# A change to a kernel

A Trainium2 kernel in raw Bass. Each change is traced through the code before it is run; then its result is given, and at the end why.

## The inputs

From the reference program:

~~~python
kernel_name = 'mk_hybrid_d1_jaxref_r8_079c1e'
~~~

The reference program's inputs, by name, type and shape:

~~~text
L0_attn_a_x: float32 [16, 512, 128]
L0_attn_a_norm_w: float32 [128]
L0_attn_a_in_proj_w: float32 [512, 128]
L0_attn_a_conv_w: float32 [256, 4]
L0_attn_a_conv_b: float32 [256]
L0_attn_a_x_proj_w: float32 [40, 256]
L0_attn_a_dt_w: float32 [256, 8]
L0_attn_a_dt_b: float32 [256]
L0_attn_a_A_log: float32 [256, 16]
L0_attn_a_Dp: float32 [256]
L0_attn_a_out_proj_w: float32 [128, 256]
L0_attn_a_ff_w1: float32 [128, 128]
L0_attn_a_ff_b1: float32 [128]
L0_attn_a_ff_w2: float32 [128, 128]
L0_attn_a_ff_b2: float32 [128]
L0_attn_a_ff_ln_w: float32 [128]
L0_attn_a_ff_ln_b: float32 [128]
L0_attn_b_W_in: float32 [128, 128]
L0_attn_b_b_in: float32 [128]
L0_attn_b_B_mat: float32 [128, 16]
L0_attn_b_C_mat: float32 [16, 128]
L0_attn_b_W_B: float32 [128, 128]
L0_attn_b_b_B: float32 [128]
L0_attn_b_W_D: float32 [128, 128]
L0_attn_b_b_D: float32 [128]
L0_attn_b_W_out: float32 [128, 128]
L0_attn_b_b_out: float32 [128]
L0_attn_b_W_ig: float32 [128, 16]
L0_attn_b_b_ig: float32 [16]
L0_attn_b_W_fg: float32 [128, 16]
L0_attn_b_b_fg: float32 [16]
L0_attn_b_gamma: float32 [128]
L0_attn_b_beta: float32 [128]
L0_ffn_w_q: float32 [128, 1024]
L0_ffn_keys: float32 [8, 32, 2, 64]
L0_ffn_w_down: float32 [8192, 128]
L0_ffn_w_up: float32 [8192, 128]
~~~

## The kernel

This version passes the check below. Parts that the changes do not touch are left out, as marked.

~~~python
from contextlib import ExitStack
import concourse.bass as bass
from concourse import mybir
ALU = mybir.AluOpType
ACT = mybir.ActivationFunctionType
F32 = mybir.dt.float32
BF16 = mybir.dt.bfloat16
I32 = mybir.dt.int32
U32 = mybir.dt.uint32
AX_X = mybir.AxisListType.X
P = 128
NB, T = 16, 512
NT = T // P
DI = 256
NH = DI // P
NS = 16
NK = 4
DR = 8
HEADS, KEYS, DK = 8, 32, 64
GR = 2 * HEADS
SIM = GR * KEYS
EPS = 1e-5
EXP_AND_LN = "natural_log_exp_and_others"
GELU_AND_TANH = "gelu_and_others"
SILU = "silu_and_others"
SIGMOID = "sigmoid_and_others"
BC = 2 * NS
PART = (0, 64, 96)
DT0 = 32
IG, FG, BX = 0, 32, 64
NDA = 4
NBC = 3
NP = 4
NCR = 1
BUFFER = [n % NP for n in range(NS)]
HALF = NT // 2
SPREAD = [(0, 0)] + [x for n in range(NS) for x in ((0, n + 1), (1, n)) if x[1] < NS]
LEAD = 3
PRE, CORE, POST = "pre", "core", "post"
OFFSET = {PRE: 1, CORE: 0, POST: -1}
DEPTH = 4
LAST_ITERATION = NB - 1 + DEPTH
LOOP_FROM, LOOP_TO = 5, 15
TURN = 4 * NS
TAPS_SLOT = 5
SLOTS = {
# ... lines 47 to 52 left out
    "pe_out": (POST, (0,)),
    "pe_ff1": (POST, (0,)),
    "pe_ff2": (POST, (5,)),
    "pe_ln_a": (POST, (10,)),
    "pe_turn_e1": (POST, (24,)),
    "pe_sim_e1": (POST, (30, 35, 43, 45)),
    "pe_flip_e1": (POST, (40, 49)),
    "pe_code_e1": (POST, (40, 50)),
    "pe_sum_e1": (POST, (89, 97)),
    "pe_turn_b": (POST, (118,)),
    "pe_xp": (POST, (118,)),
    "pe_gate": (POST, (119,)),
    "pe_y": (POST, (125,)),
    "pe_z": (POST, (138,)),
    "pe_ln_c": (POST, (139,)),
    "pe_turn_e2": (POST, (174,)),
    "pe_sim_e2": (POST, (175, 177, 182, 183)),
    "pe_flip_e2": (POST, (179, 185)),
    "pe_code_e2": (POST, (181, 190)),
    "pe_sum_e2": (POST, (245, 247)),
    "act_rstd_x": (PRE, (0,)),
    "act_rms_x": (PRE, (3,)),
    "act_keep_x": (PRE, (37,)),
    "act_norm_x": (PRE, (8,)),
# ... lines 77 to 85 left out
    "act_out": (POST, (1,)),
    "act_gelu": (POST, (7,)),
    "act_rstd_a": (POST, (8,)),
    "act_rstd_e1": (POST, (18,)),
    "act_norm_e1": (POST, (23,)),
    "act_turn_e1": (POST, (25,)),
    "act_flip_e1": (POST, (43, 49)),
    "act_gelu_e1": (POST, (74, 78)),
    "act_scale_e1": (POST, (76, 85, 87, 92)),
    "act_out_e1": (POST, (92, 101)),
    "act_rstd_b": (POST, (109,)),
    "act_norm_b": (POST, (112,)),
    "act_turn_b": (POST, (123,)),
    "act_xp": (POST, (124,)),
    "act_gate": (POST, (126,)),
    "act_tanh": (POST, (138,)),
    "act_rstd_c": (POST, (139,)),
    "act_rstd_e2": (POST, (157,)),
    "act_norm_e2": (POST, (173,)),
    "act_turn_e2": (POST, (175,)),
    "act_flip_e2": (POST, (180, 190)),
    "act_gelu_e2": (POST, (230, 240)),
    "act_scale_e2": (POST, (243, 246, 246, 247)),
    "act_out_e2": (POST, (250, 252)),
    "dve_stats_x": (PRE, (0,)),
    "dve_square_x": (PRE, (5,)),
    "dve_shift_x": (PRE, (9,)),
# ... lines 113 to 129 left out
    "pool_delta": (PRE, (63,)),
    "pool_x1": (POST, (11,)),
    "pool_x3": (POST, (140,)),
    "pool_fetch_e1": (POST, (56, 58, 63, 66)),
    "pool_fetch_e2": (POST, (205, 222, 223, 234)),
    "sp_xres": (POST, (26,)),
    "sp_store": (POST, (220,)),
}
LAST_SLOTS = {
    "pe_out": (POST, (0,)),
    "pe_ff1": (POST, (0,)),
    "pe_ff2": (POST, (0,)),
    "pe_ln_a": (POST, (9,)),
    "pe_turn_e1": (POST, (22,)),
    "pe_sim_e1": (POST, (22, 25, 31, 36)),
    "pe_flip_e1": (POST, (25, 42)),
    "pe_code_e1": (POST, (26, 48)),
    "pe_sum_e1": (POST, (83, 90)),
    "pe_turn_b": (POST, (116,)),
    "pe_xp": (POST, (121,)),
    "pe_gate": (POST, (124,)),
    "pe_y": (POST, (124,)),
    "pe_z": (POST, (144,)),
    "pe_ln_c": (POST, (147,)),
    "pe_turn_e2": (POST, (173,)),
    "pe_sim_e2": (POST, (175, 179, 182, 186)),
    "pe_flip_e2": (POST, (179, 189)),
    "pe_code_e2": (POST, (181, 190)),
    "pe_sum_e2": (POST, (248, 254)),
    "act_out": (POST, (0,)),
    "act_gelu": (POST, (0,)),
    "act_rstd_a": (POST, (3,)),
    "act_rstd_e1": (POST, (11,)),
    "act_norm_e1": (POST, (23,)),
    "act_turn_e1": (POST, (23,)),
    "act_flip_e1": (POST, (33, 47)),
    "act_gelu_e1": (POST, (76, 79)),
    "act_scale_e1": (POST, (82, 86, 89, 96)),
    "act_out_e1": (POST, (97, 102)),
    "act_rstd_b": (POST, (111,)),
    "act_norm_b": (POST, (113,)),
    "act_turn_b": (POST, (122,)),
    "act_xp": (POST, (124,)),
    "act_gate": (POST, (125,)),
    "act_tanh": (POST, (128,)),
    "act_rstd_c": (POST, (144,)),
    "act_rstd_e2": (POST, (151,)),
    "act_norm_e2": (POST, (169,)),
    "act_turn_e2": (POST, (172,)),
    "act_flip_e2": (POST, (184, 189)),
    "act_gelu_e2": (POST, (218, 250)),
    "act_scale_e2": (POST, (230, 248, 251, 251)),
    "act_out_e2": (POST, (253, 255)),
    "dve_x1": (POST, (6,)),
    "dve_stats_e1": (POST, (10,)),
    "dve_shift_e1": (POST, (20,)),
# ... lines 186 to 204 left out
POOL_STATES = (1, 9, 11)
DVE_STATES = tuple(n for n in range(NS) if n not in POOL_STATES)
def offset(phase, slot):
    return OFFSET[phase] - slot // TURN
def due(stage, i, q, slot):
    phase, slots = SLOTS[stage]
    last = isinstance(i, int) and i >= NB and stage in LAST_SLOTS
    for k, own in enumerate(slots):
        new = LAST_SLOTS[stage][1][k] if last else own
        both = last and i == NB and new // TURN < own // TURN
        for x in (own, new) if both else (new,):
            o = offset(phase, x)
            assert -DEPTH <= o <= OFFSET[phase] and new // TURN <= own // TURN
            if x % TURN == slot and (not isinstance(i, int) or 0 <= i + o < NB):
                yield i + o, (q + o) % 2, k
def at(b, per, k=0):
    return b * per + (k + 1)
def later(b):
    return not (isinstance(b, int) and b == 0)
def second(b):
    return not (isinstance(b, int) and b < 2)
def phases(i):
    return {p for p, o in OFFSET.items() if p != POST and 0 <= i + o < NB}
def run_pipeline(eng, iteration):
    iteration(-1, 1, phases(-1))
    for i in range(LOOP_FROM):
        iteration(i, i % 2, phases(i))
    every = {PRE, CORE}
    with eng.Fori(LOOP_FROM, LOOP_TO - 1, 2) as i:
        iteration(i, LOOP_FROM % 2, every)
        iteration(i + 1, 1 - LOOP_FROM % 2, every)
    for i in range(LOOP_TO, LAST_ITERATION + 1):
        iteration(i, i % 2, phases(i))
def build(nc, A):
    with ExitStack() as ctx:
        def sb(name, shape, dt=F32):
            return ctx.enter_context(nc.sbuf_tensor(name, shape, dt))
        def sem(name):
            return ctx.enter_context(nc.semaphore(name))
# ... lines 244 to 262 left out
        ident16 = sb("ident16", [P, P], BF16)
# ... lines 264 to 306 left out
        class Experts:
            def __init__(self, n):
# ... lines 309 to 327 left out
                self.normed = sem(f"e{n}_normed")
                self.turned = sem(f"e{n}_turned")
                self.turned_sb = sem(f"e{n}_turned_sb")
                self.sim = sem(f"e{n}_sim")
                self.topped = sem(f"e{n}_topped")
                self.masked = sem(f"e{n}_masked")
                self.flipped = sem(f"e{n}_flipped")
                self.flipped_sb = sem(f"e{n}_flipped_sb")
                self.coded = sem(f"e{n}_coded")
                self.picks = sem(f"e{n}_picks")
                self.indexed = sem(f"e{n}_indexed")
                self.opened = sem(f"e{n}_opened")
                self.fetched = [sem(f"e{n}_fetched{t}") for t in range(NT)]
                self.dotted = sem(f"e{n}_dotted")
# ... lines 342 to 346 left out
        e1, e2 = Experts(1), Experts(2)
        bcast = [ctx.enter_context(nc.psum_tensor(f"bcast{k}", [P, 1, T], F32)) for k in range(NBC)]
        ysum = ctx.enter_context(nc.psum_tensor("ysum", [P, NH, T], F32))
        bank = [ctx.enter_context(nc.psum_tensor(f"bank{k}", [P, T], F32)) for k in range(3)]
# ... lines 351 to 442 left out
        def everywhere(row):
            return row.partition_broadcast(P)
# ... lines 445 to 464 left out
        FIRST = len(first_loads) + len(first_padded)
        LOADS = len(loads)
        with nc.Block() as setup:
            @setup.sync
            def _(sp):
                sp.dma_start(x_in[:], A["x"][0]).then_inc(x_loaded, 16)
                for dst, src in first_loads[1::2]:
                    sp.dma_start(dst, src).then_inc(first_in, 16)
                sp.wait_ge(cleared, 1)
                for dst, src in first_padded[1::2]:
                    sp.dma_start(dst, src).then_inc(first_in, 16)
            @setup.gpsimd
            def _(pool):
                pool.memset(ident[:], 0.0).then_inc(made, 1)
                pool.wait_ge(made, 1)
                pool.affine_select(out=ident[:], in_=ident[:], compare_op=ALU.not_equal, fill=1.0, base=0,
                                   pattern=[[-1, P]], channel_multiplier=1).then_inc(made, 1)
                pool.iota(powers_i, pattern=[[2 * KEYS, P // KEYS]], base=127 + 2 * KEYS - 2,
                          channel_multiplier=-2).then_inc(made, 1)
                pool.wait_ge(made, 3)
                pool.tensor_scalar(out=powers_i, in0=powers_i, scalar1=0.0, scalar2=254.0, op0=ALU.max,
                                   op1=ALU.min).then_inc(made, 1)
                pool.wait_ge(made, 4)
                pool.tensor_scalar(out=powers_i, in0=powers_i, scalar1=float(1 << 23), scalar2=None,
                                   op0=ALU.mult).then_inc(made, 1)
                pool.wait_ge(made, 5)
                pool.affine_select(out=powers_f, in_=powers_f, compare_op=ALU.is_ge, fill=0.0, base=0,
                                   pattern=[[-KEYS, P // KEYS]], channel_multiplier=1).then_inc(made, 1)
                pool.wait_ge(made, 6)
                pool.affine_select(out=powers_f, in_=powers_f, compare_op=ALU.is_ge, fill=0.0, base=KEYS - 1,
                                   pattern=[[KEYS, P // KEYS]], channel_multiplier=-1).then_inc(made, 1)
            @setup.vector
            def _(dve):
                for tile in (w_xproj, w_dt, w_gate, w_c):
                    nc.vector.memset(tile[:], 0.0)
                nc.vector.memset(b_gate[:], 0.0).then_inc(cleared, 1)
                for tile in (xrT, split[0], split[1], dbl, gates):
                    nc.vector.memset(tile[:], 0.0)
                nc.vector.memset(dA[:, :, :, 0:1], 0.0)
                nc.vector.memset(eps[:], EPS)
                dve.wait_ge(made, 7)
                nc.vector.tensor_copy(powers[:], powers_f)
                nc.vector.tensor_copy(ident16[:], ident[:])
                nc.vector.tensor_scalar(minus[:], ident[:], -1.0, None, ALU.mult)
                dve.wait_ge(cleared, 1)
                nc.vector.tensor_tensor(pick[:], ident[:, 0:BC], ident[:, PART[1]:PART[1] + BC],
                                        ALU.add).then_inc(cleared, 1)
                dve.wait_ge(cleared, 2)
                nc.vector.tensor_tensor(pick[:], pick[:], ident[:, PART[2]:PART[2] + BC], ALU.add)
            @setup.scalar
            def _(act):
                for dst, src in first_loads[0::2]:
                    act.dma_start(dst, src).then_inc(first_in, 16)
                act.wait_ge(cleared, 1)
                for dst, src in first_padded[0::2]:
                    act.dma_start(dst, src).then_inc(first_in, 16)
        def multiplied(c, n):
            if n in POOL_STATES:
                return pool_read, at(c, len(POOL_STATES), POOL_STATES.index(n))
            return read_out, at(c, len(DVE_STATES), DVE_STATES.index(n))
        def spread_used(c, k):
            w, n = SPREAD[k]
            if w == 0:
                return fed, at(c, NS, n)
            if n in POOL_STATES:
                return c_kept, at(c, len(POOL_STATES), POOL_STATES.index(n))
            return multiplied(c, n)
        block = ctx.enter_context(nc.Block())
        @block.sync
        def _(sp):
            def iteration(i, q, has):
                if isinstance(i, int) and i == -1:
                    for dst, src in loads:
                        sp.dma_start(dst, src).then_inc(weights_in, 16)
                b = {p: i + o for p, o in OFFSET.items()}
                if PRE in has:
                    n = b[PRE]
                    if later(n):
                        sp.wait_ge(p_normed, at(n - 1, 1))
                        sp.wait_ge(p_kept, at(n - 1, 1))
                    if later(n):
                        sp.dma_start(x_in[:], A["x"][n]).then_inc(x_loaded, 16)
                for slot in range(TURN):
                    for m, r, _ in due("sp_xres", i, q, slot):
                        if later(m):
                            sp.wait_ge(x1_done, at(m - 1, 1))
                        sp.dma_start(x_res[:].rearrange("p (a d) -> p a d", a=NT),
                                     A["x"][m]).then_inc(xres_loaded, 16)
                    for m, r, _ in due("sp_store", i, q, slot):
                        sp.wait_ge(e2.added, at(m, 2, 1))
                        sp.dma_start(A["y"][m], x3[r][:]).then_inc(stored, 16)
            run_pipeline(sp, iteration)
            sp.wait_ge(stored, 16 * NB)
        @block.tensor
        def _(pe):
            busy, half_done = {}, set()
            def claim(k, i):
                assert k not in half_done
                if k in busy:
                    s, per, nth, off = busy[k]
                    pe.wait_ge(s, at(i + off, per, nth))
            def fill(k, i, m, stage, step, s, per, nth=0):
                phase, slots = SLOTS[stage]
                busy[k] = (s, per, nth, m - i if isinstance(i, int) else offset(phase, slots[step]))
            def turn(k, src, s):
                for t in range(NT):
                    mm = nc.tensor.transpose(bank[k][:, t * P:(t + 1) * P], src[:, t, :], ident[:])
                mm.then_inc(s, 1)
            def token_major(k, src, weight, rest_of, centring, s):
                for t in range(NT):
                    tok = slice(t * P, (t + 1) * P)
                    nc.tensor.matmul(bank[k][:, tok], src[:, tok], weight[:], start=True, stop=False,
                                     skip_group_check=True)
                    mm = nc.tensor.matmul(bank[k][:, tok], rest_of[:, tok], centring[:], start=False,
                                          stop=True, skip_group_check=True)
                mm.then_inc(s, 1)
            def experts_sim(e, k, i, m, stage, t):
                claim(k, i)
                if t == 0:
                    pe.wait_ge(e.turned_sb, at(m, 1))
                nc.tensor.matmul(bank[k][:], e.xnT[:, t * P:(t + 1) * P], w_sim[:], start=True,
                                 stop=True).then_inc(e.sim, 1)
                fill(k, i, m, stage, t, e.masked, NT, t)
            def experts_flip(e, k, i, m, stage, half):
                claim(k, i)
                pe.wait_ge(e.masked, at(m, NT, (half + 1) * HALF - 1))
                flat = bank[k][:].bitcast(BF16)
                for t in range(HALF):
                    for c in range(SIM // P):
                        mm = nc.tensor.transpose(flat[:, t * SIM + c * P:t * SIM + (c + 1) * P],
                                                 e.mask[:, t, c * P:(c + 1) * P], ident16[:])
                mm.then_inc(e.flipped, 1)
                fill(k, i, m, stage, half, e.flipped_sb, 2, half)
            def experts_code(e, k, i, m, stage, half):
                claim(k, i)
                pe.wait_ge(e.flipped_sb, at(m, 2, half))
                for t in range(HALF):
                    for c in range(SIM // P):
                        at_g = t * GR + c * (P // KEYS)
                        mm = nc.tensor.matmul(bank[k][:, at_g:at_g + P // KEYS], e.flip[:, t, c * P:(c + 1) * P],
                                              powers[:], start=True, stop=True, skip_group_check=True)
                mm.then_inc(e.coded, 1)
                fill(k, i, m, stage, half, e.indexed, 2, half)
            def experts_sum(e, k, i, m, stage, half, residual):
                tiles = slice(half * HALF, (half + 1) * HALF)
                total = bank[k][:].rearrange("p (t d) -> p t d", t=NT)[:, tiles, :]
# ... lines 611 to 615 left out
                nc.tensor.matmul(total, ident[:], residual[:, tiles, :], start=True, stop=False,
                                 skip_group_check=True)
                pe.wait_ge(e.scaled, at(m, NT, (half + 1) * HALF - 1))
                for h in range(HEADS):
                    mm = nc.tensor.matmul(total, ident[:], e.rows[:, tiles, h, P:2 * P], start=False,
                                          stop=(h == HEADS - 1), skip_group_check=True)
                mm.then_inc(e.summed, 1)
                if half == 1:
                    half_done.remove(k)
# ... lines 625 to 638 left out
            def iteration(i, q, has):
# ... lines 640 to 645 left out
                def spread(c, part, k):
                    w, n = SPREAD[k]
                    if k == 0:
                        pe.wait_ge(split_done, at(c, 1))
                    if k >= NBC:
                        pe.wait_ge(*spread_used(c, k - NBC))
                    elif later(c):
                        pe.wait_ge(*spread_used(c - 1, max(x for x in range(2 * NS) if x % NBC == k)))
                    r = w * NS + n
                    nc.tensor.matmul(bcast[k % NBC][:, 0, :], pick[:, r:r + 1].to_broadcast([P, P]), part[:],
                                     start=True, stop=True).then_inc((b_spread, c_spread)[w], 1)
                for slot in range(TURN):
# ... lines 658 to 660 left out
                    if CORE in has and part == 0:
# ... lines 662 to 666 left out
                        for k in [n - 1] * (n > 0) + [n] * (n == NS - 1):
                            pe.wait_ge(*multiplied(c, k))
                            for j in range(NH):
                                mm = nc.tensor.matmul(ysum[:, j, :], ident[:], hp[:, BUFFER[k], j, :],
                                                      start=(k == 0), stop=(k == NS - 1))
                            mm.then_inc(y_sum, 1)
                    for m, r, _ in due("pe_skip", i, q, slot):
                        pe.wait_ge(skip_scaled, at(m, 1))
                        for j in range(NH):
                            nc.tensor.matmul(ysum[:, j, :], ident[:], ucs[r][:, j, :], start=False, stop=False)
                    for m, r, k in due("pe_sim_e2", i, q, slot):
                        experts_sim(e2, 0, i, m, "pe_sim_e2", k)
                    for m, r, k in due("pe_flip_e2", i, q, slot):
                        experts_flip(e2, 0, i, m, "pe_flip_e2", k)
                    for m, r, k in due("pe_code_e2", i, q, slot):
                        experts_code(e2, 0, i, m, "pe_code_e2", k)
                    for m, r, _ in due("pe_turn_x", i, q, slot):
                        claim(0, i)
                        pe.wait_ge(p_normed, at(m, 1))
                        turn(0, xr, p_turned)
                        fill(0, i, m, "pe_turn_x", 0, p_turned_sb, 1)
                    for m, r, k in due("pe_conv", i, q, slot):
# ... lines 689 to 696 left out
                        else:
                            mm = nc.tensor.matmul(bank[0][:], w_res[:, (k - NH) * P:(k - NH + 1) * P],
                                                  xrT[:, NK - 1:NK - 1 + T], start=True, stop=True)
                        mm.then_inc(conv_mm, 1)
                        fill(0, i, m, "pe_conv", k, conv_sb, 2 * NH, k)
                    for m, r, _ in due("pe_xproj", i, q, slot):
                        claim(0, i)
                        pe.wait_ge(silu_done, at(m, 1))
                        for j in range(NH):
                            mm = nc.tensor.matmul(bank[0][:], w_xproj[:, j, :], ucs[r][:, j, :],
                                                  start=(j == 0), stop=(j == NH - 1))
                        mm.then_inc(dbl_mm, 1)
                        fill(0, i, m, "pe_xproj", 0, dbl_sb, 1)
                    for m, r, k in due("pe_rest", i, q, slot):
# ... lines 711 to 721 left out
                    for m, r, _ in due("pe_turn_e2", i, q, slot):
                        claim(0, i)
                        pe.wait_ge(e2.normed, at(m, 1))
                        turn(0, e2.xn, e2.turned)
                        fill(0, i, m, "pe_turn_e2", 0, e2.turned_sb, 1)
# ... lines 727 to 731 left out
                    for m, r, _ in due("pe_out", i, q, slot):
# ... lines 733 to 738 left out
                        for t in range(NT):
                            mm = nc.tensor.matmul(bank[1][:, t * P:(t + 1) * P], xn0[r][:, t, :], ident[:],
                                                  start=False, stop=True, skip_group_check=True)
                        mm.then_inc(a_out, 1)
                        fill(1, i, m, "pe_out", 0, a_out_sb, 1)
                    for m, r, _ in due("pe_ff1", i, q, slot):
                        claim(1, i)
                        pe.wait_ge(a_out_sb, at(m, 1))
                        nc.tensor.matmul(bank[1][:], w_ff1[:], outT[:], start=True, stop=True).then_inc(a_h1, 1)
                        fill(1, i, m, "pe_ff1", 0, a_h1_sb, 1)
                    for m, r, _ in due("pe_ff2", i, q, slot):
# ... lines 750 to 758 left out
                        claim(1, i)
                        pe.wait_ge(e1.normed, at(m, 1))
                        turn(1, e1.xn, e1.turned)
                        fill(1, i, m, "pe_turn_e1", 0, e1.turned_sb, 1)
                    for m, r, k in due("pe_sim_e1", i, q, slot):
                        experts_sim(e1, 1, i, m, "pe_sim_e1", k)
                    for m, r, k in due("pe_flip_e1", i, q, slot):
                        experts_flip(e1, 1, i, m, "pe_flip_e1", k)
                    for m, r, k in due("pe_code_e1", i, q, slot):
                        experts_code(e1, 1, i, m, "pe_code_e1", k)
                    for m, r, _ in due("pe_z", i, q, slot):
                        claim(2, i)
                        pe.wait_ge(b_y_sb, at(m, 1))
                        token_major(2, xnbT, w_y, xpT, centre, b_z)
# ... lines 773 to 784 left out
                    for m, r, _ in due("pe_xp", i, q, slot):
                        claim(2, i)
                        pe.wait_ge(b_turned_sb, at(m, 1))
                        nc.tensor.matmul(bank[2][:], w_xp[:], xnbT[:], start=True, stop=True).then_inc(b_xp_mm, 1)
                        fill(2, i, m, "pe_xp", 0, b_xp_sb, 1)
                    for m, r, _ in due("pe_gate", i, q, slot):
                        claim(2, i)
                        pe.wait_ge(b_xp_sb, at(m, 1))
                        nc.tensor.matmul(bank[2][:], w_gate[:], xpT[:], start=True, stop=True).then_inc(b_gate_mm, 1)
                        fill(2, i, m, "pe_gate", 0, b_fed, 1)
                    for m, r, _ in due("pe_y", i, q, slot):
                        claim(2, i)
                        nc.tensor.matmul(bank[2][:], w_d[:], xpT[:], start=True, stop=False)
                        pe.wait_ge(b_scanned, at(m, 1))
                        nc.tensor.matmul(bank[2][:], w_c[:], gates[:], start=False, stop=True).then_inc(b_y_mm, 1)
                        fill(2, i, m, "pe_y", 0, b_y_sb, 1)
                    for m, r, k in due("pe_sum_e2", i, q, slot):
# ... lines 802 to 804 left out
        def _(act):
            table = [None]
            def needs(name):
                if table[0] != name:
                    act.preload_act_table_set(name)
                    table[0] = name
            def inverse_root(var, ln, out, logged, ln_at, done, scale=1.0):
                nc.scalar.activation(ln[:], var, ACT.Ln, bias=eps[:, 0:1], scale=scale).then_inc(logged, 1)
                act.wait_ge(logged, ln_at)
                nc.scalar.activation(out[:], ln[:], ACT.Exp, scale=-0.5).then_inc(done, 1)
            def normalise(dst, src, scale, offset, s):
                for t in range(NT):
                    op = nc.scalar.activation(dst[:, t, :], src[:, t, :], ACT.Identity, scale=scale[:, t:t + 1],
                                              bias=offset[:, t:t + 1])
                op.then_inc(s, 1)
            def tokens(k):
                return bank[k][:].rearrange("p (t d) -> p t d", t=NT)
            def squared(k, out, total, s, m):
                if later(m):
                    act.wait_ge(s, at(m - 1, 1))
                for t in range(NT):
                    op = nc.scalar.activation(out[:, t, :], tokens(k)[:, t, :], ACT.Square,
                                              accum_out=total[:, t:t + 1])
                op.then_inc(s, 1)
                act.wait_ge(s, at(m, 1))
            def experts_rstd(e, m):
                needs(EXP_AND_LN)
                act.wait_ge(e.stats, at(m, 2, 1))
                inverse_root(e.mv[:, :, 1], e.ln, e.rs, e.logged, at(m, 1), e.rstd)
            def experts_norm(e, rows, m):
                act.wait_ge(e.shifted, at(m, 1))
                if later(m):
                    act.wait_ge(e.turned, at(m - 1, 1))
                    act.wait_ge(e.dotted, at(m - 1, NT, NT - 1))
                normalise(e.xn, rows, e.rs, e.off, e.normed)
            def experts_turned(e, k, m):
                act.wait_ge(e.turned, at(m, 1))
                nc.scalar.activation(e.xnT[:], bank[k][:], ACT.Copy).then_inc(e.turned_sb, 1)
            def experts_flip(e, k, m, half):
                act.wait_ge(e.flipped, at(m, 2, half))
                if half == 1:
                    act.wait_ge(e.coded, at(m, 2, 0))
                elif later(m):
                    act.wait_ge(e.coded, at(m - 1, 2, 1))
                nc.scalar.activation(e.flip[:].rearrange("p t g -> p (t g)"), bank[k][:].bitcast(BF16),
                                     ACT.Copy).then_inc(e.flipped_sb, 1)
            def experts_gelu(e, m, half):
                tiles = slice(half * HALF, (half + 1) * HALF)
                needs(GELU_AND_TANH)
                act.wait_ge(e.dotted, at(m, NT, (half + 1) * HALF - 1))
                nc.scalar.activation(e.act[:, tiles, :], e.dot[:, tiles, :], ACT.Gelu).then_inc(e.gelu, 1)
            def experts_out(e, k, dst, m, half):
                tiles = slice(half * HALF, (half + 1) * HALF)
                act.wait_ge(e.summed, at(m, 2, half))
                nc.scalar.activation(dst[:, tiles, :], tokens(k)[:, tiles, :], ACT.Copy).then_inc(e.added, 1)
            def experts_scale(e, m, t):
                if t % HALF == 0:
                    act.wait_ge(e.weighed, at(m, 2, t // HALF))
                for h in range(HEADS):
                    row = e.rows[:, t, h, P:2 * P]
                    op = nc.scalar.activation(row, row, ACT.Copy, scale=e.coef[:, t, h:h + 1])
                op.then_inc(e.scaled, 1)
            def iteration(i, q, has):
# ... lines 868 to 884 left out
                for slot in range(TURN):
                    n, part = divmod(slot, TURN // NS)
                    if CORE in has and part == 0:
                        for k in range(LEAD + 1) if n == 0 else [n + LEAD] if n + LEAD < NS else []:
                            decays_of(k)
                        if n in POOL_STATES:
# ... lines 891 to 896 left out
                            nc.scalar.activation(c_row[:, k % NCR, :], bcast[SPREAD.index((1, n)) % NBC][:, 0, :],
                                                 ACT.Copy).then_inc(c_kept, 1)
                    for m, r, _ in due("act_rstd_x", i, q, slot):
                        needs(EXP_AND_LN)
# ... lines 901 to 916 left out
                        nc.scalar.activation(outT[:], bank[1][:], ACT.Identity,
                                             bias=b_ff2[:, 0:1]).then_inc(a_out_sb, 1)
                    for m, r, _ in due("act_tanh", i, q, slot):
                        needs(GELU_AND_TANH)
                        act.wait_ge(b_y_mm, at(m, 1))
                        nc.scalar.activation(xnbT[:], bank[2][:], ACT.Tanh, bias=b_d[:, 0:1]).then_inc(b_y_sb, 1)
                    for m, r, k in due("act_flip_e1", i, q, slot):
                        experts_flip(e1, 1, m, k)
                    for m, r, k in due("act_gelu_e1", i, q, slot):
                        experts_gelu(e1, m, k)
                    for m, r, _ in due("act_gelu", i, q, slot):
                        needs(GELU_AND_TANH)
                        act.wait_ge(a_h1, at(m, 1))
                        nc.scalar.activation(h1T[:], bank[1][:], ACT.Gelu, bias=b_ff1[:, 0:1]).then_inc(a_h1_sb, 1)
# ... lines 931 to 966 left out
                    for m, r, _ in due("act_turn_x", i, q, slot):
                        act.wait_ge(p_turned, at(m, 1))
                        nc.scalar.activation(xrT[:, NK - 1:NK - 1 + T], bank[0][:], ACT.Copy).then_inc(p_turned_sb, 1)
                    for m, r, k in due("act_conv", i, q, slot):
                        act.wait_ge(conv_mm, at(m, 2 * NH, k))
# ... lines 972 to 983 left out
                    for m, r, _ in due("act_dbl", i, q, slot):
                        act.wait_ge(dbl_mm, at(m, 1))
                        nc.scalar.activation(dbl[:], bank[0][:], ACT.Copy)
                        nc.scalar.activation(split[r][:], bank[0][:], ACT.Copy).then_inc(dbl_sb, 1)
                    for m, r, k in due("act_split", i, q, slot):
                        act.wait_ge(rest_mm, at(m, 2, k))
                        nc.scalar.activation(split[r][PART[k + 1]:, :], bank[0][PART[k + 1]:, :],
                                             ACT.Copy).then_inc((part2, split_done)[k], 1)
                    for m, r, k in due("act_soft", i, q, slot):
                        act.wait_ge(dt_mm, at(m, NH, k))
# ... lines 994 to 1021 left out
                    for m, r, _ in due("act_turn_b", i, q, slot):
                        act.wait_ge(b_turned, at(m, 1))
                        nc.scalar.activation(xnbT[:], bank[2][:], ACT.Copy).then_inc(b_turned_sb, 1)
                    for m, r, _ in due("act_xp", i, q, slot):
                        act.wait_ge(b_xp_mm, at(m, 1))
# ... lines 1027 to 1033 left out
                    for m, r, _ in due("act_rstd_e2", i, q, slot):
                        experts_rstd(e2, m)
                    for m, r, _ in due("act_norm_e2", i, q, slot):
                        experts_norm(e2, x3[r], m)
                    for m, r, _ in due("act_turn_e2", i, q, slot):
                        experts_turned(e2, 0, m)
                    for m, r, k in due("act_flip_e2", i, q, slot):
                        experts_flip(e2, 0, m, k)
                    for m, r, k in due("act_gelu_e2", i, q, slot):
                        experts_gelu(e2, m, k)
                    for m, r, t in due("act_scale_e2", i, q, slot):
                        experts_scale(e2, m, t)
                    for m, r, k in due("act_out_e2", i, q, slot):
                        experts_out(e2, 1, x3[r], m, k)
# ... lines 1048 to 1050 left out
        def _(dve):
            def statistics(src, st, mv, s, base):
                for t in range(NT):
                    op = nc.vector.bn_stats(st[:, t, :], src[:, t, :])
                op.then_inc(s, 1)
                dve.wait_ge(s, base)
                nc.vector.memset(idle_dve[:], 0.0)
                for t in range(NT):
                    op = nc.vector.bn_aggr(mv[:, t, :], st[:, t, :])
                op.then_inc(s, 1)
            def tokens(k):
                return bank[k][:].rearrange("p (t d) -> p t d", t=NT)
            def negative_mean(out, mv, scale, s):
                nc.vector.scalar_tensor_tensor(out=out[:], in0=mv[:, :, 0], scalar=-1.0, in1=scale[:],
                                               op0=ALU.mult, op1=ALU.mult).then_inc(s, 1)
            def residual(dst, k, scale, rest_of, s):
                for t in range(NT):
                    op = nc.vector.scalar_tensor_tensor(out=dst[:, t, :], in0=tokens(k)[:, t, :],
                                                        scalar=scale[:, t:t + 1], in1=rest_of[:, t, :],
                                                        op0=ALU.mult, op1=ALU.add)
                op.then_inc(s, 1)
            def experts_top(e, k, n, t):
                half, place = divmod(t, HALF)
                dve.wait_ge(e.sim, at(n, NT, t))
                sims = bank[k][:].rearrange("p (g k) -> p g k", g=GR)
                nc.vector.tensor_reduce(e.top[:, t, :], sims, AX_X, ALU.max).then_inc(e.topped, 1)
                if half == 1:
                    dve.wait_ge(e.flipped, at(n, 2, 0))
                elif later(n):
                    dve.wait_ge(e.flipped, at(n - 1, 2, 1))
                dve.wait_ge(e.topped, at(n, NT, t))
                nc.vector.tensor_tensor(e.mask[:, place, :].rearrange("p (g k) -> p g k", g=GR), sims,
                                        e.top[:, t, :].unsqueeze(2).to_broadcast([P, GR, KEYS]),
                                        ALU.is_equal).then_inc(e.masked, 1)
            def experts_index(e, k, n, half):
                tiles = slice(half * HALF, (half + 1) * HALF)
                codes = bank[k][:].bitcast(I32)[:, 0:HALF * GR].rearrange("p (t g) -> p t g", t=HALF)
                dve.wait_ge(e.coded, at(n, 2, half))
                nc.vector.tensor_scalar(e.bits[:, tiles, :], codes, 23, None,
                                        ALU.logical_shift_right).then_inc(e.picks, 1)
# ... lines 1091 to 1100 left out
            def experts_dot(e, n, t):
                dve.wait_ge(e.fetched[t], (n + 1) * (16 * HEADS))
                for h in range(HEADS):
                    row = e.rows[:, t, h, 0:P]
                    op = nc.vector.tensor_tensor_reduce(row, row, e.xn[:, t, :], 1.0, 0.0, ALU.mult, ALU.add,
                                                        e.dot[:, t, h:h + 1])
                op.then_inc(e.dotted, 1)
            def experts_weigh(e, n, half):
                tiles = slice(half * HALF, (half + 1) * HALF)
                dve.wait_ge(e.gelu, at(n, 2, half))
                nc.vector.scalar_tensor_tensor(out=e.coef[:, tiles, :], in0=e.score[:, tiles, :], scalar=0.0,
                                               in1=e.act[:, tiles, :], op0=ALU.max,
                                               op1=ALU.mult).then_inc(e.weighed, 1)
            def scale_taps():
                dve.wait_ge(first_in, 16 * FIRST)
                nc.vector.tensor_scalar(in_t, in_t, norm_w[:, 0:1], None, ALU.mult).then_inc(tapped, 1)
                dve.wait_ge(tapped, 1)
                nc.vector.tensor_copy(w_res[:], in_t[:, DI:2 * DI])
                for k in range(NK):
                    op = nc.vector.tensor_tensor(w_taps[:, k, :], in_t[:, 0:DI], taps[:, k, :], ALU.mult)
                op.then_inc(tapped, 1)
# ... lines 1122 to 1149 left out
                def spread_tile(w, n):
                    return bcast[SPREAD.index((w, n)) % NBC][:].to_broadcast([P, NH, T])
                def feed(c, src, n):
                    if n == 0:
                        dve.wait_ge(du_done, at(c, 1))
                    dve.wait_ge(b_spread, at(c, NS, n))
                    before = [k for k in range(n) if BUFFER[k] == BUFFER[n]]
                    if before:
                        dve.wait_ge(y_sum, at(c, NS, before[-1]))
                    elif later(c):
                        dve.wait_ge(y_sum, at(c - 1, NS, max(k for k in range(NS) if BUFFER[k] == BUFFER[n])))
                    nc.vector.tensor_tensor(hp[:, BUFFER[n], :, :], src[:], spread_tile(0, n),
                                            ALU.mult).then_inc(fed, 1)
# ... lines 1163 to 1264 left out
        def _(pool):
            def fetch(e, n, t):
                if t % HALF == 0:
                    pool.wait_ge(e.indexed, at(n, 2, t // HALF))
                    if later(n):
                        pool.wait_ge(e.summed, at(n - 1, 2, t // HALF))
                    pool.sem_inc(e.opened, 1)
                for h in range(HEADS):
                    pool.indirect_dma_start(
                        e.rows[:, t, h, :], None, A["experts"],
                        bass.IndirectOffsetOnAxis(ap=e.index[:, t, h:h + 1], axis=0)).then_inc(e.fetched[t], 16)
            def iteration(i, q, has):
                if isinstance(i, int) and i == 0:
                    pool.wait_ge(cleared, 8)
                b = {p: i + o for p, o in OFFSET.items()}
                for slot in range(TURN):
                    n, part = divmod(slot, TURN // NS)
                    if CORE in has and part == 0 and n in POOL_STATES:
                        c, k = b[CORE], POOL_STATES.index(n)
                        pool.wait_ge(scanned, at(c, NS, n))
                        pool.wait_ge(c_kept, at(c, len(POOL_STATES), k))
                        state = hp[:, BUFFER[n], :, :]
                        pool.tensor_tensor(state, state,
                                           c_row[:, k % NCR, :].unsqueeze(1).to_broadcast([P, NH, T]),
                                           ALU.mult).then_inc(pool_read, 1)
                    for m, r, _ in due("pool_x1", i, q, slot):
                        rows = x_res[:].rearrange("p (t d) -> p t d", t=NT)
                        pool.wait_ge(xres_loaded, (m + 1) * 16)
                        pool.tensor_tensor(rows, rows, ln_b[:].unsqueeze(1).to_broadcast([P, NT, P]),
                                           ALU.add).then_inc(a_shift, 1)
                    for m, r, _ in due("pool_x3", i, q, slot):
                        pool.wait_ge(e1.added, at(m, 2, 1))
                        pool.wait_ge(b_turned, at(m, 1))
                        pool.tensor_tensor(xnb[:], x2[:], beta[:].unsqueeze(1).to_broadcast([P, NT, P]),
                                           ALU.add).then_inc(c_shift, 1)
                    for m, r, _ in due("pool_delta", i, q, slot):
                        pool.wait_ge(dt_log, at(m, 1))
                        pool.tensor_tensor(delta[r][:], delta[r][:], du[r][:], ALU.add).then_inc(delta_done, 1)
                        pool.wait_ge(delta_done, at(m, 1))
                        if second(m):
                            pool.wait_ge(fed, at(m - 2, NS, NS - 1))
                        pool.tensor_tensor(du[r][:], delta[r][:], ucs[r][:, 0:NH, :], ALU.mult).then_inc(du_done, 1)
                    for m, r, t in due("pool_fetch_e2", i, q, slot):
                        fetch(e2, m, t)
                    for m, r, t in due("pool_fetch_e1", i, q, slot):
                        fetch(e1, m, t)
            run_pipeline(pool, iteration)
def kernel(**inputs):
# ... lines 1313 to 1315 left out
    def a(name):
        return np.asarray(inputs["L0_attn_a_" + name])
    def b(name):
        return np.asarray(inputs["L0_attn_b_" + name])
    def f(name):
        return np.asarray(inputs["L0_ffn_" + name])
    def halves(v):
        return v.reshape(NH, P, -1).transpose(1, 0, 2)
# ... lines 1324 to 1349 left out
    tensors = {k: nc.dram_tensor("in_" + k, v.shape, mybir.dt.from_np(v.dtype), kind="ExternalInput").ap()
               for k, v in data.items()}
    tensors["x"] = tensors["x"].rearrange("b (t p) d -> b p t d", p=P)
    y = nc.dram_tensor("y", (NB, T, P), F32, kind="ExternalOutput").ap()
# ... lines 1354 to 1357 left out
~~~

## The check

Each version is built for the chip and then run in the instruction-level simulator with its race detector on. The run must end, and the outputs must be finite and agree with the reference within bounds. A version can fail by a data race, a semaphore race, a deadlock, NaN or inf, wrong values, a read of memory that it has not written, or a refusal by the build. The simulator fills memory that was never written with NaN and refuses most reads of bytes that still belong to an earlier tile.

## Change 1, to the kernel above

~~~diff
--- before.py
+++ after.py
@@ -34,6 +34,7 @@
 NCR = 1
 BUFFER = [n % NP for n in range(NS)]
 HALF = NT // 2
+FLIPS = 16 * HALF * (SIM // P)
 SPREAD = [(0, 0)] + [x for n in range(NS) for x in ((0, n + 1), (1, n)) if x[1] < NS]
 LEAD = 3
 PRE, CORE, POST = "pre", "core", "post"
@@ -56,7 +57,6 @@
     "pe_ln_a": (POST, (10,)),
     "pe_turn_e1": (POST, (24,)),
     "pe_sim_e1": (POST, (30, 35, 43, 45)),
-    "pe_flip_e1": (POST, (40, 49)),
     "pe_code_e1": (POST, (40, 50)),
     "pe_sum_e1": (POST, (89, 97)),
     "pe_turn_b": (POST, (118,)),
@@ -67,7 +67,6 @@
     "pe_ln_c": (POST, (139,)),
     "pe_turn_e2": (POST, (174,)),
     "pe_sim_e2": (POST, (175, 177, 182, 183)),
-    "pe_flip_e2": (POST, (179, 185)),
     "pe_code_e2": (POST, (181, 190)),
     "pe_sum_e2": (POST, (245, 247)),
     "act_rstd_x": (PRE, (0,)),
@@ -89,7 +88,7 @@
     "act_rstd_e1": (POST, (18,)),
     "act_norm_e1": (POST, (23,)),
     "act_turn_e1": (POST, (25,)),
-    "act_flip_e1": (POST, (43, 49)),
+    "sp_flip_e1": (POST, (43, 49)),
     "act_gelu_e1": (POST, (74, 78)),
     "act_scale_e1": (POST, (76, 85, 87, 92)),
     "act_out_e1": (POST, (92, 101)),
@@ -103,7 +102,7 @@
     "act_rstd_e2": (POST, (157,)),
     "act_norm_e2": (POST, (173,)),
     "act_turn_e2": (POST, (175,)),
-    "act_flip_e2": (POST, (180, 190)),
+    "sp_flip_e2": (POST, (180, 190)),
     "act_gelu_e2": (POST, (230, 240)),
     "act_scale_e2": (POST, (243, 246, 246, 247)),
     "act_out_e2": (POST, (250, 252)),
@@ -142,7 +141,6 @@
     "pe_ln_a": (POST, (9,)),
     "pe_turn_e1": (POST, (22,)),
     "pe_sim_e1": (POST, (22, 25, 31, 36)),
-    "pe_flip_e1": (POST, (25, 42)),
     "pe_code_e1": (POST, (26, 48)),
     "pe_sum_e1": (POST, (83, 90)),
     "pe_turn_b": (POST, (116,)),
@@ -153,7 +151,6 @@
     "pe_ln_c": (POST, (147,)),
     "pe_turn_e2": (POST, (173,)),
     "pe_sim_e2": (POST, (175, 179, 182, 186)),
-    "pe_flip_e2": (POST, (179, 189)),
     "pe_code_e2": (POST, (181, 190)),
     "pe_sum_e2": (POST, (248, 254)),
     "act_out": (POST, (0,)),
@@ -162,7 +159,7 @@
     "act_rstd_e1": (POST, (11,)),
     "act_norm_e1": (POST, (23,)),
     "act_turn_e1": (POST, (23,)),
-    "act_flip_e1": (POST, (33, 47)),
+    "sp_flip_e1": (POST, (33, 47)),
     "act_gelu_e1": (POST, (76, 79)),
     "act_scale_e1": (POST, (82, 86, 89, 96)),
     "act_out_e1": (POST, (97, 102)),
@@ -176,7 +173,7 @@
     "act_rstd_e2": (POST, (151,)),
     "act_norm_e2": (POST, (169,)),
     "act_turn_e2": (POST, (172,)),
-    "act_flip_e2": (POST, (184, 189)),
+    "sp_flip_e2": (POST, (184, 189)),
     "act_gelu_e2": (POST, (218, 250)),
     "act_scale_e2": (POST, (230, 248, 251, 251)),
     "act_out_e2": (POST, (253, 255)),
@@ -332,7 +329,6 @@
                 self.topped = sem(f"e{n}_topped")
                 self.masked = sem(f"e{n}_masked")
                 self.flipped = sem(f"e{n}_flipped")
-                self.flipped_sb = sem(f"e{n}_flipped_sb")
                 self.coded = sem(f"e{n}_coded")
                 self.picks = sem(f"e{n}_picks")
                 self.indexed = sem(f"e{n}_indexed")
@@ -532,6 +528,16 @@
         block = ctx.enter_context(nc.Block())
         @block.sync
         def _(sp):
+            def flip(e, n, half):
+                sp.wait_ge(e.masked, at(n, NT, (half + 1) * HALF - 1))
+                if half == 1:
+                    sp.wait_ge(e.coded, at(n, 2, 0))
+                elif later(n):
+                    sp.wait_ge(e.coded, at(n - 1, 2, 1))
+                for t in range(HALF):
+                    for c in range(SIM // P):
+                        chunk = slice(c * P, (c + 1) * P)
+                        sp.dma_start_transpose(e.flip[:, t, chunk], e.mask[:, t, chunk]).then_inc(e.flipped, 16)
             def iteration(i, q, has):
                 if isinstance(i, int) and i == -1:
                     for dst, src in loads:
@@ -550,6 +556,10 @@
                             sp.wait_ge(x1_done, at(m - 1, 1))
                         sp.dma_start(x_res[:].rearrange("p (a d) -> p a d", a=NT),
                                      A["x"][m]).then_inc(xres_loaded, 16)
+                    for m, r, k in due("sp_flip_e2", i, q, slot):
+                        flip(e2, m, k)
+                    for m, r, k in due("sp_flip_e1", i, q, slot):
+                        flip(e1, m, k)
                     for m, r, _ in due("sp_store", i, q, slot):
                         sp.wait_ge(e2.added, at(m, 2, 1))
                         sp.dma_start(A["y"][m], x3[r][:]).then_inc(stored, 16)
@@ -585,19 +595,9 @@
                 nc.tensor.matmul(bank[k][:], e.xnT[:, t * P:(t + 1) * P], w_sim[:], start=True,
                                  stop=True).then_inc(e.sim, 1)
                 fill(k, i, m, stage, t, e.masked, NT, t)
-            def experts_flip(e, k, i, m, stage, half):
-                claim(k, i)
-                pe.wait_ge(e.masked, at(m, NT, (half + 1) * HALF - 1))
-                flat = bank[k][:].bitcast(BF16)
-                for t in range(HALF):
-                    for c in range(SIM // P):
-                        mm = nc.tensor.transpose(flat[:, t * SIM + c * P:t * SIM + (c + 1) * P],
-                                                 e.mask[:, t, c * P:(c + 1) * P], ident16[:])
-                mm.then_inc(e.flipped, 1)
-                fill(k, i, m, stage, half, e.flipped_sb, 2, half)
             def experts_code(e, k, i, m, stage, half):
                 claim(k, i)
-                pe.wait_ge(e.flipped_sb, at(m, 2, half))
+                pe.wait_ge(e.flipped, at(m, 2, half) * FLIPS)
                 for t in range(HALF):
                     for c in range(SIM // P):
                         at_g = t * GR + c * (P // KEYS)
@@ -676,8 +676,6 @@
                             nc.tensor.matmul(ysum[:, j, :], ident[:], ucs[r][:, j, :], start=False, stop=False)
                     for m, r, k in due("pe_sim_e2", i, q, slot):
                         experts_sim(e2, 0, i, m, "pe_sim_e2", k)
-                    for m, r, k in due("pe_flip_e2", i, q, slot):
-                        experts_flip(e2, 0, i, m, "pe_flip_e2", k)
                     for m, r, k in due("pe_code_e2", i, q, slot):
                         experts_code(e2, 0, i, m, "pe_code_e2", k)
                     for m, r, _ in due("pe_turn_x", i, q, slot):
@@ -762,8 +760,6 @@
                         fill(1, i, m, "pe_turn_e1", 0, e1.turned_sb, 1)
                     for m, r, k in due("pe_sim_e1", i, q, slot):
                         experts_sim(e1, 1, i, m, "pe_sim_e1", k)
-                    for m, r, k in due("pe_flip_e1", i, q, slot):
-                        experts_flip(e1, 1, i, m, "pe_flip_e1", k)
                     for m, r, k in due("pe_code_e1", i, q, slot):
                         experts_code(e1, 1, i, m, "pe_code_e1", k)
                     for m, r, _ in due("pe_z", i, q, slot):
@@ -840,14 +836,6 @@
             def experts_turned(e, k, m):
                 act.wait_ge(e.turned, at(m, 1))
                 nc.scalar.activation(e.xnT[:], bank[k][:], ACT.Copy).then_inc(e.turned_sb, 1)
-            def experts_flip(e, k, m, half):
-                act.wait_ge(e.flipped, at(m, 2, half))
-                if half == 1:
-                    act.wait_ge(e.coded, at(m, 2, 0))
-                elif later(m):
-                    act.wait_ge(e.coded, at(m - 1, 2, 1))
-                nc.scalar.activation(e.flip[:].rearrange("p t g -> p (t g)"), bank[k][:].bitcast(BF16),
-                                     ACT.Copy).then_inc(e.flipped_sb, 1)
             def experts_gelu(e, m, half):
                 tiles = slice(half * HALF, (half + 1) * HALF)
                 needs(GELU_AND_TANH)
@@ -920,8 +908,6 @@
                         needs(GELU_AND_TANH)
                         act.wait_ge(b_y_mm, at(m, 1))
                         nc.scalar.activation(xnbT[:], bank[2][:], ACT.Tanh, bias=b_d[:, 0:1]).then_inc(b_y_sb, 1)
-                    for m, r, k in due("act_flip_e1", i, q, slot):
-                        experts_flip(e1, 1, m, k)
                     for m, r, k in due("act_gelu_e1", i, q, slot):
                         experts_gelu(e1, m, k)
                     for m, r, _ in due("act_gelu", i, q, slot):
@@ -1037,8 +1023,6 @@
                         experts_norm(e2, x3[r], m)
                     for m, r, _ in due("act_turn_e2", i, q, slot):
                         experts_turned(e2, 0, m)
-                    for m, r, k in due("act_flip_e2", i, q, slot):
-                        experts_flip(e2, 0, m, k)
                     for m, r, k in due("act_gelu_e2", i, q, slot):
                         experts_gelu(e2, m, k)
                     for m, r, t in due("act_scale_e2", i, q, slot):
@@ -1075,9 +1059,9 @@
                 sims = bank[k][:].rearrange("p (g k) -> p g k", g=GR)
                 nc.vector.tensor_reduce(e.top[:, t, :], sims, AX_X, ALU.max).then_inc(e.topped, 1)
                 if half == 1:
-                    dve.wait_ge(e.flipped, at(n, 2, 0))
+                    dve.wait_ge(e.flipped, at(n, 2, 0) * FLIPS)
                 elif later(n):
-                    dve.wait_ge(e.flipped, at(n - 1, 2, 1))
+                    dve.wait_ge(e.flipped, at(n - 1, 2, 1) * FLIPS)
                 dve.wait_ge(e.topped, at(n, NT, t))
                 nc.vector.tensor_tensor(e.mask[:, place, :].rearrange("p (g k) -> p g k", g=GR), sims,
                                         e.top[:, t, :].unsqueeze(2).to_broadcast([P, GR, KEYS]),
~~~

### Trace

**Step 1. Inventory, in diff order.**
- New constant `FLIPS = 16 * HALF * (SIM // P)`.
- `SLOTS` and `LAST_SLOTS` lose `pe_flip_e1`/`pe_flip_e2`. The `act_flip_*` names become `sp_flip_*` with the same slots.
- `Experts` loses the semaphore `flipped_sb`.
- SP gains `flip(e, n, half)`: waits on `masked` and `coded`, then `dma_start_transpose` from `e.mask` to `e.flip`, each adding 16 to `e.flipped`.
- SP's slot loop gains the two flip stages between `sp_xres` and `sp_store`.
- PE loses `experts_flip`, with its claims and fills on bank 0 (e2) and bank 1 (e1). `experts_code` now waits on `e.flipped` times `FLIPS`.
- ACT loses `experts_flip` and its calls.
- DVE `experts_top` scales its two `flipped` waits by `FLIPS`.

**Step 2. The constant.** `HALF` = 2, `SIM` = 16*32 = 512 and `SIM // P` = 4, so one half issues 8 DMAs and `FLIPS` = 128. The last target is `at(15, 2, 1) * 128` = 32*128 = 4096. The counts agree with the issued increments.

**Step 3. Operand legality.** Each transpose takes a [128, 128] two-byte chunk of `mask` and lands in `flip`, in SBUF. The PE version transposed this mask with `ident16` into a BF16 view. The Trainium skill's DMA page wants HWDGE, an SBUF destination, a 2-byte dtype and 32-byte alignment. SP is HWDGE, and chunks step 256 bytes. The allocations of `mask` and `flip` are left out (partly left out: `__init__`), so their base addresses cannot be checked. All printed transposes come from one issuing engine, so the page's warning about two transposing streams is not met in the printed lines.

**Step 4. Can one half's increments satisfy another half's wait?** Half 0 of batch 0 issues 8 DMAs, reaching 128. Half 1 issues only after `sp.wait_ge(e.coded, at(n, 2, 0))`. PE raises that only after `pe.wait_ge(e.flipped, at(m, 2, half) * FLIPS)`, i.e. 128. Half 0 of batch 1 waits for `coded` = 2, which follows 256. No DMAs of two halves are in flight together on this semaphore, and each wait asks for the full total.

**Step 5. Overwrites of `mask` and `flip`.** DVE writes mask for t = 2 after `flipped` >= 128, so half 0's source reads are over. For t = 0 of batch n it waits for `at(n - 1, 2, 1) * FLIPS`. `flip` is rewritten only after the matching `coded`, which `mm.then_inc(e.coded, 1)` raises on the last matmul reading it. The first read of `flip` follows the full count. These accesses are ordered.

**Step 6. PE banks without the flips.** For e1, PE order is sim 30, 35, code 40, sim 43, 45, code 50. Code 0 claims bank 1 through `masked` for t = 1, and sim 2 claims it through `indexed` for half 0. The removed middle claim is replaced by these. For e2 the order on bank 0 is sim 175, 177, code 181, sim 182, 183, code 190, with the same shape.

**Step 7. SP's own order.** Moving the copy onto SP puts it behind SP's older waits. With `TURN` = 64 and `OFFSET[POST]` = -1:
- `sp_xres` 26: slot 26, batch i-1.
- `sp_store` 220: 220//64 = 3, so slot 28, batch i-4.
- `sp_flip_e1` 43, 49: slots 43 and 49, batch i-1.
- `sp_flip_e2` 180, 190: slots 52 and 62, batch i-3.

The x load at iteration start needs norms and keeps of the previous iteration only, and xres needs `x1_done` of the previous batch. Question: does the store at slot 28 block the flip at slot 43 on something that needs that flip?

**Step 8. What the store waits on.** `sp.wait_ge(e2.added, at(m, 2, 1))`. In iteration 4, m = 0 and the target is 2. `e2.added` is raised by `experts_out(e2, 1, x3[r], m, k)` on ACT, at `act_out_e2` (250, 252): 250-192 = 58 and 252-192 = 60, offset -4, batch 0, iteration 4. So SP sits at slot 28 until ACT finishes slot 60 of the same iteration. That was harmless while SP had nothing later that others needed within the iteration.

**Step 9. What ACT's slot 60 waits on.** `act.wait_ge(e.summed, at(m, 2, half))` for batch 0, half 1, is 2. It is raised by PE's `mm.then_inc(e.summed, 1)` at `pe_sum_e2` (245, 247): slots 53 and 55, offset -4, batch 0, iteration 4. Even half 0 comes at PE slot 53.

**Step 10. What stands before PE slot 53.** `pe_code_e1` (40, 50) gives slot 40, offset -1, batch 3 in iteration 4. It executes `pe.wait_ge(e.flipped, at(3, 2, 0) * FLIPS)` = 7*128 = 896. Batches 0 to 2 supplied 6*128 = 768 in iterations 1 to 3. The missing 128 come only from SP's `flip(e1, 3, 0)` at slot 43 of iteration 4, behind the store wait at slot 28.

The cycle is: SP slot 28 waits for ACT slot 60; ACT slot 60 waits for PE slot 55; PE slot 40 waits for SP slot 43. Each engine's waits are executed in program order, so no timing escapes it.

**Step 11. Can the cycle be escaped through tables or earlier iterations?** `LAST_SLOTS` applies only when `i >= NB`, and i = 4 is a Python-unrolled trip before `LOOP_FROM` = 5. In iterations 1 to 3 the store yields nothing, since i-4 < 0, so those trips pass. In iteration 4, `0 <= i + o` is 0 <= 0, so the store is emitted. The order of `due` calls inside one slot is irrelevant, since 28 < 43. No other printed line raises `e1.flipped` or `e2.added`. The cycle stays closed.

**Step 12. Remaining places.** `ident16` is still written by DVE and merely has no printed reader. ACT's loss of the flips removes its waits on `flipped`/`coded`; their purposes are taken over by SP's waits in step 5.

**Step 13. Weighing.** The transfers themselves are ordered and counted correctly. The fault is placement: SP's store waits for the end of the iteration before serving a flip that PE needs in its middle. It is certain on every schedule, first in iteration 4, with no race found ahead of it. The forecast is that the kernel stops there with SP, PE and ACT waiting on each other.

Verdict before the run: it deadlocks (chance of passing: 3 in 100).

### Result

The version deadlocked.

~~~text
DeadlockException: Deadlock detected!
simulate(): machine quiescent with 33 timeline(s) still parked — deadlock:
  core 0 I-1804: parked on SemWait { wait: SyncWait { sync_type: semaphore, id: 110, ant_name: Some("e1_flipped"), wait_mode: sem_ge_imm, wait_value: Some(896), wait_reg: None }, receive_overhead_ns: 29 }
  core 0 I-251: parked on SemWait { wait: SyncWait { sync_type: semaphore, id: 149, ant_name: Some("e2_added"), wait_mode: sem_ge_imm, wait_value: Some(2), wait_reg: None }, receive_overhead_ns: 0 }
  core 0 I-4526: parked on SemWait { wait: SyncWait { sync_type: semaphore, id: 177, ant_name: Some("dt_mm"), wait_mode: sem_ge_imm, wait_value: Some(11), wait_reg: None }, receive_overhead_ns: 4 }
  core 0 I-7265: parked on SemWait { wait: SyncWait { sync_type: semaphore, id: 111, ant_name: Some("e1_coded"), wait_mode: sem_ge_imm, wait_value: Some(7), wait_reg: None }, receive_overhead_ns: 7 }
[cut]
~~~

## Trying a fix

Steps 7 to 10 found it. I-251 is SP's store wait, `e2_added` at 2, in slot 28 of iteration 4; I-1804 is parked on `e1_flipped` at 896, which needs the flip queued behind that store. The store must follow all of the iteration's flips.

~~~diff
--- before.py
+++ after.py
@@ -561,4 +561,5 @@
                     for m, r, k in due("sp_flip_e1", i, q, slot):
                         flip(e1, m, k)
+                for slot in range(TURN):
                     for m, r, _ in due("sp_store", i, q, slot):
                         sp.wait_ge(e2.added, at(m, 2, 1))
~~~

The second slot loop issues the store after both experts' flips, whatever slot a left-out `LAST_SLOTS` entry gives it. The wait for ACT slot 60 then holds back only the next iteration's loads, as it did before the change. The flips' counts and overwrite waits looked ordered. Remaining risks are the left-out allocation of `flip`, a left-out DVE wait, and a hidden race that ACT's removed waits had covered. Chance of passing: 82 in 100.

The patched version passed the check.

The run confirms that `sp_store` behind the flips breaks the cycle; the patched version was not run on a chip. It cures the fault and keeps the change. "must follow all of the iteration's flips" is too strong for iteration 4: ACT's slot 60 does not need the flip at slot 62. Trip 16 does need all four, and trips 17 and 18 need both of the e2 flips, the only ones that they issue. The wait in the store also holds back more than the next iteration's loads: the next iteration's flips now stand behind it too. That closes no cycle, since the `e2.added` that the store awaits needs none of them. Slot 220 now fixes only the store's batch, so its place among SP's work is given up.

## Why change 1 failed

The deciding rule comes from the code: an engine's waits run in program order, so a wait that needs another engine's later slot blocks everything behind it. The wait in the store also stands in the passing kernel. There ACT made the flip copy, and no printed SP work after slot 28 was needed by PE in the same iteration. A chip would hang too; the Trainium skill's page on hangs names unsatisfiable semaphore waits as a cause.

The trace in hindsight. Steps 7 to 10 decided it, and their targets for SP's wait on `e2.added` (2) and PE's wait on `e1.flipped` (896) stand in the message. The printed part of the message does not show ACT at slot 60: the wait on `dt_mm` at 11 is ACT's `act_soft` wait for batch 5, which PE has yet to serve and which holds ACT before the later slot.

Step 3 rested on left-out allocations for the dtype and alignment of `mask` and `flip`, and says so for the base addresses. The first run did not reach later iterations, so it left the `flipped` ordering of steps 4 and 5 open for those. The patched version ran to its end under the race detector with the transposes and their waits unchanged, which agrees with those steps. It showed no second fault.

To carry over. When work that other engines need moves onto an engine with a fixed program order, compare its slot with every earlier wait on that engine, and follow each such wait to see whether it needs the moved work. Include the first iteration in which a deeply offset stage such as the store becomes active.
